# A change to a kernel

A Trainium2 kernel in raw Bass. Each change is traced through the code before it is run; then its result is given, and at the end why.

## The inputs

The reference program's inputs, by name, type and shape:

~~~text
x: float32 [64, 32, 128]
ctx_1024: float32 [64, 257, 128]
L0_xattn_Wv: float32 [128, 128]
L0_xattn_Wk: float32 [128, 128]
L0_xattn_Wq: float32 [128, 128]
L0_xattn_Wo: float32 [128, 128]
L0_xattn_bo: float32 [128]
L0_attn_W_dkv: float32 [128, 32]
L0_attn_W_uk: float32 [32, 512]
L0_attn_W_uv: float32 [32, 512]
L0_attn_W_dq: float32 [128, 64]
L0_attn_W_uq: float32 [64, 512]
L0_attn_W_qr: float32 [64, 256]
L0_attn_W_kr: float32 [128, 32]
L0_attn_W_out: float32 [512, 128]
L0_attn_idx_wq: float32 [128, 256]
L0_attn_idx_wk: float32 [128, 64]
L0_attn_idx_w: float32 [4]
L0_attn_raw_delta: float32 [16]
L0_ffn_w_router: float32 [8, 128]
L0_ffn_w_gate: float32 [8, 352, 128]
L0_ffn_w_up: float32 [8, 352, 128]
L0_ffn_w_down: float32 [8, 128, 352]
~~~

## The kernel

This version passes the check below. Parts that the changes do not touch are left out, as marked.

~~~python
import concourse.bass as bass
from concourse import mybir
from contextlib import ExitStack
import math
F32 = mybir.dt.float32
F32R = mybir.dt.float32r
ALU = mybir.AluOpType
ACT = mybir.ActivationFunctionType
AX = mybir.AxisListType
# ... lines 10 to 17 stand in the diff
NH, DH, DR = 8, 64, 32
CKV, CQ = 32, 64
E, I = 8, 352
TB = 4
U = E * I // 128
PARTS = 3
STARTS = [n for n in range(U) if n == 0 or 128 * n // I != (128 * n - 128) // I or (128 * n + 127) // I != (128 * n - 1) // I]
Q = len(STARTS)
def run_of(n):
    return max(q for q in range(Q) if STARTS[q] <= n)
# ... lines 28 to 31 left out
def bc(ap, shape):
    return ap.broadcast_to(shape)
def f(ap):
# ... lines 35 to 41 stand in the diff
        def sb(name, shape, dt=F32, stack=held):
            return stack.enter_context(nc.sbuf_tensor(name, shape, dt))
        def sem(name):
            return held.enter_context(nc.semaphore(name))
        X = sb("X", [128, T, D])
        I128 = sb("I128", [128, 128])
# ... lines 48 to 55 left out
        WA = sb("WA", [CQ, NH, 2, 32])
        Wvo = sb("Wvo", [128, 2, D])
        cosT = sb("cosT", [128, 16])
        sinT = sb("sinT", [128, 16])
# ... lines 60 to 66 stand in the diff
        GH, GL = sb("GH", [128, U, 128], F32R), sb("GL", [128, U, 128], F32R)
        UH, UL = sb("UH", [128, U, 128], F32R), sb("UL", [128, U, 128], F32R)
        WH, WL = sb("WH", [128, U, D], F32R), sb("WL", [128, U, D], F32R)
# ... lines 70 to 84 stand in the diff
        OT = sb("OT", [128, 128], F32, first)
        WqS, WkS, WvS, WoS = (sb(n, [128, 128], F32, first) for n in ("WqS", "WkS", "WvS", "WoS"))
        boB = sb("boB", [128, D], F32, first)
        HM = sb("HM", [128, G], F32, first)
        small = sb("small", [128, 6, 16], F32, first)
        cpos, spos = sb("cpos", [128, 16], F32, first), sb("spos", [128, 16], F32, first)
# ... lines 91 to 97 stand in the diff
        xl = sb("xl", [128, 2, 128], F32, second)
        xlT = sb("xlT", [128, 2, 128], F32, second)
        cqT = sb("cqT", [CQ, 2, 128], F32, second)
        RR = sb("RR", [128, 2, 9, 32], F32, second)
        AB = sb("AB", [128, 2, 9, 32], F32, second)
        EX = sb("EX", [128, 2, 9, 32], F32, second)
        LG = sb("LG", [128, 2, 9, 32], F32, second)
        SPL = sb("SPL", [128, 2, 9, 2, 16], F32, second)
        MC = sb("MC", [128, 2, 9, 2, 16], F32, second)
        MS = sb("MS", [128, 2, 9, 2, 16], F32, second)
        TT = sb("TT", [128, 2, 10, 2, 32], F32, second)
        XT = sb("XT", [128, 2, 5, 128], F32, second)
        SS = sb("SS", [128, 2, 8, 32], F32, second)
        SD = sb("SD", [128, 2, 8, 32], F32, second)
        SE = sb("SE", [128, 2, 8, 32], F32, second)
        SN = sb("SN", [128, 2, 8, 32], F32, second)
        PTb = sb("PTb", [128, 2, 8, 32], F32, second)
        CKB = sb("CKB", [128, 2, 4, 32], F32, second)
        nm8 = sb("nm8", [128, 2, 8], F32, second)
# ... lines 117 to 131 stand in the diff
        hH, hL = sb("hH", [128, 6, 512], F32R), sb("hL", [128, 6, 512], F32R)
        YS = sb("YS", [128, 512])
        PS = held.enter_context(nc.psum_tensor("PS", [128, 8, 512], F32))
        bank = [PS[:, i, :] for i in range(8)]
        in_x = [sem(f"in_x{n}") for n in range(4)]
        in_ident, in_sa, in_wqk, in_attn, in_moe, in_rot = (sem("in_" + n) for n in ("ident", "sa", "wqk", "attn", "moe", "rot"))
        in_ctx = [sem(f"in_ctx{j}") for j in range(4)]
        ln_step, std_ready, ln_out = sem("ln_step"), sem("std_ready"), sem("ln_out")
        x1_stats, x2_stats = sem("x1_stats"), sem("x2_stats")
        ln_turned, ln_copied = sem("ln_turned"), sem("ln_copied")
        q_ready, q_scaled = sem("q_ready"), sem("q_scaled")
        pad_set = sem("pad_set")
        x_biased = sem("x_biased")
        rot_step, rot_act = sem("rot_step"), sem("rot_act")
        absorbed, absorbed_out = sem("absorbed"), sem("absorbed_out")
        in_sel = sem("in_sel")
# ... lines 148 to 153 stand in the diff
            sem("o_summed"), sem("wo_done"), sem("x1_ready"))
        b = {n: sem("b_" + n) for n in (
            "xl", "turned", "xlT", "cqT", "kv", "q", "rr", "abs", "exp", "ln", "copied", "sp", "mc", "ms",
            "rot", "dup", "T", "xt_a", "xt_v", "s", "ss", "max", "sub", "se", "sum", "inv", "norm", "pt", "pv",
            "os", "o", "x2", "pe_ready", "kr", "ckv", "blocks")}
        c = {n: sem("c_" + n) for n in (
            "xe", "turned", "xeT", "xeH", "xeL", "logits", "tk", "pair", "comb", "combT", "ct", "cbm", "cb",
# ... lines 161 to 168 stand in the diff
            return 2 * i + s - 1
        LN_STEPS = 8
        def finish_norm(v, n):
            done = [LN_STEPS * n]
            def step(ins):
                ins.then_inc(ln_step, 1)
                done[0] += 1
                return done[0]
            half, dif, dev = lnt[:, 0, :], lnt[:, 1, :], lnt[:, 2, :]
# ... lines 178 to 194 left out
        def _(sp):
            sp.dma_start(small[:, 0, :], bc(raw_delta.unsqueeze(0), [128, 16])).then_inc(in_rot, 16)
            for dst, src in ((cpos, cos_pos), (spos, sin_pos), (BM, own_sequence)):
                sp.dma_start(dst[:, :], src).then_inc(in_rot, 16)
# ... lines 199 to 211 stand in the diff
                sp.dma_start(dst, src).then_inc(in_attn, 16)
# ... lines 213 to 218 stand in the diff
            sp.dma_start(UW[:, :, :], w_up).then_inc(in_moe, 16)
            sp.dma_start(DW[:, :, :], w_down).then_inc(in_moe, 16)
            sp.dma_start(wrT[:, :], w_router).then_inc(in_moe, 16)
            sp.dma_start(rank[:, :], expert_rank).then_inc(in_moe, 16)
            with sp.Fori(2, T) as i:
                for j in range(4):
                    load_ctx(4 * i + j, j)
            sp.wait_ge(x1_stats, 2 * T)
            sp.dma_start(SEL[:, :, :], expert_sel).then_inc(in_sel, 16)
            sp.sem_inc(out_free, 1)
            with sp.Fori(0, TB) as tb:
                sp.wait_ge(c["out"], 4 * tb + 4)
                sp.dma_start(out[bass.ds(tb * 512, 512), :].rearrange("(t p) d -> p t d", p=128), OUT[:, :, :]).then_inc(stored, 16)
                sp.wait_ge(stored, 16 * tb + 16)
# ... lines 233 to 252 stand in the diff
                if counts(k):
                    g.wait_ge(o_summed, k)
                g.tensor_tensor(O2[:, :, :], OM[:, 0:2, :], OM[:, 2:4, :], ALU.add).then_inc(o_halved, 1)
                g.wait_ge(o_halved, k + 1)
                if j == 0 and counts(unit):
# ... lines 258 to 268 stand in the diff
            for j in range(4):
                mask_queries(j, j)
            g.wait_ge(ln_out, T)
            for n in range(4):
# ... lines 273 to 278 stand in the diff
                for j in range(4):
                    step(4 * i + j, j, i)
            for k in range(B - 4, B):
                step(k, k % 4, T - 1, True)
            sum_heads(B - 1, 3, T - 1)
            g.wait_ge(in_sel, 16)
            g.tensor_copy(SELr[:, :, :], SEL[:, :, :]).then_inc(sel_ready, 1)
            def first_stage(i):
                for s in range(2):
# ... lines 288 to 291 left out
                    g.tensor_tensor(CKB[:, s, :, :], bc(TT[:, s, 8, 0, :].unsqueeze(1), [128, 4, 32]),
                                    bc(BM[:, :].unsqueeze(2), [128, 4, 32]), ALU.mult).then_inc(b["blocks"], 1)
                for s in range(2):
                    w = first_of(i, s)
                    g.wait_ge(b["sp"], w)
                    full = [128, 9, 2, 16]
                    g.tensor_tensor(MS[:, s, :, :, :], SPL[:, s, :, :, :], bc(sinT[:, :].unsqueeze(1).unsqueeze(1), full), ALU.mult).then_inc(b["ms"], 1)
# ... lines 299 to 314 left out
            def weighted(tb, n):
                q = run_of(n)
                at = U * tb + n
                g.wait_ge(c["cb"], Q * tb + q + 1)
                g.wait_ge(c["hu"], at + 1)
                if counts(at - 1):
# ... lines 321 to 327 stand in the diff
                for n in range(U):
                    weighted(tb, n)
        @block.scalar
        def _(a):
            a.wait_ge(in_rot, 64)
            a.activation(small[:, 1, :], small[:, 0, :], ACT.Exp, scale=-1.0).then_inc(rot_act, 1)
# ... lines 334 to 336 left out
            a.wait_ge(in_wqk, 96)
            root(a, 0)
            def normed_out(n):
                a.wait_ge(ln_turned, n + 1)
                a.activation(XLT[:, 512 * n:512 * n + 512], bank[n][:, :], ACT.Copy).then_inc(ln_copied, 1)
            def scale_queries(n):
# ... lines 343 to 385 stand in the diff
                for j in range(4):
                    step(4 * i + j, j)
            for k in range(B - 4, B):
                step(k, k % 4, True)
            root(a, 1)
            def normed_turned(i):
                for s in range(2):
                    a.wait_ge(b["turned"], first_of(i, s))
                    a.activation(xlT[:, s, :], bank[s][:, 0:128], ACT.Copy).then_inc(b["xlT"], 1)
            def softmax_exp(i):
                for s in range(2):
                    a.wait_ge(b["sub"], second_of(i, s))
                    a.activation(SE[:, s, :, :], SD[:, s, :, :], ACT.Exp, scale=(DH + DR) ** -0.5).then_inc(b["se"], 1)
            def softplus_exp(i):
                for s in range(2):
# ... lines 401 to 403 left out
                    a.activation(RR[:, s, 0:8, :], q[:, :, 1, :], ACT.Copy).then_inc(b["rr"], 1)
# ... lines 405 to 408 left out
                    a.activation(EX[:, s, :, :], AB[:, s, :, :], ACT.Exp, scale=-1.0).then_inc(b["exp"], 1)
            def softplus_log(i):
                for s in range(2):
                    w = first_of(i, s)
                    a.wait_ge(b["exp"], w)
                    a.activation(LG[:, s, :, :], EX[:, s, :, :], ACT.Ln, bias=1.0).then_inc(b["ln"], 1)
                for s in range(2):
                    q = bank[2 + s][:, :].rearrange("p (h c d) -> p h c d", c=2, d=32)
                    a.activation(TT[:, s, 0:8, 0, :], q[:, :, 0, :], ACT.Copy).then_inc(b["copied"], 1)
# ... lines 418 to 457 left out
            def spread(tb, q):
                a.wait_ge(c["cbm"], Q * tb + q + 1)
# ... lines 460 to 462 left out
                a.activation(CB[:, q % 2, :], bank[7][:, :], ACT.Copy).then_inc(c["cb"], 1)
            def hidden_high(tb, n):
# ... lines 465 to 469 left out
                a.activation(hH[:, slot(o), :], hc[:, o % 2, :], ACT.Copy).then_inc(c["hH"], 1)
            def summed(tb):
                a.wait_ge(c["down"], U * tb)
                a.activation(YS[:, :], bank[6][:, :], ACT.Copy).then_inc(c["ys"], 1)
            def block_of(tb, first=False):
                for n in range(U):
                    if n in STARTS and not (first and n == 0):
                        spread(tb, run_of(n))
                    gated(tb, n)
                    if n == 3 and not first:
                        summed(tb)
# ... lines 481 to 487 stand in the diff
                        hidden_high(tb, n)
            block_of(0, True)
            with a.Fori(1, TB) as tb:
# ... lines 491 to 495 left out
        def _(v):
# ... lines 497 to 499 left out
            v.tensor_scalar(sm(1), sm(1), 1.0, None, ALU.add).then_inc(rot_step, 1)
# ... lines 501 to 503 left out
            v.tensor_scalar(sm(2), sm(2), -math.pi, math.pi / 2, ALU.mult, ALU.add).then_inc(rot_step, 1)
            v.wait_ge(rot_step, 3)
            v.scalar_tensor_tensor(out=sm(4), in0=sm(2), scalar=-1.0, in1=sm(2), op0=ALU.mult, op1=ALU.max).then_inc(rot_step, 1)
            v.wait_ge(rot_step, 4)
            v.tensor_scalar(sm(4), sm(4), -1.0, math.pi / 2, ALU.mult, ALU.add).then_inc(rot_step, 1)
            v.wait_ge(rot_act, 3)
            v.scalar_tensor_tensor(out=sm(1), in0=sm(3), scalar=-2.0, in1=sm(5), op0=ALU.mult, op1=ALU.mult).then_inc(rot_step, 1)
            v.scalar_tensor_tensor(out=sm(2), in0=sm(3), scalar=2.0, in1=sm(3), op0=ALU.mult, op1=ALU.mult).then_inc(rot_step, 1)
# ... lines 512 to 514 left out
            v.tensor_tensor(cosT[:, :], cpos[:, :], sm(2), ALU.mult).then_inc(rot_step, 1)
            v.tensor_tensor(sm(0), spos[:, :], sm(1), ALU.mult).then_inc(rot_step, 1)
            v.tensor_tensor(sinT[:, :], spos[:, :], sm(2), ALU.mult).then_inc(rot_step, 1)
            v.tensor_tensor(sm(3), cpos[:, :], sm(1), ALU.mult).then_inc(rot_step, 1)
            v.wait_ge(rot_step, 12)
            v.tensor_tensor(cosT[:, :], cosT[:, :], sm(0), ALU.subtract).then_inc(rot_step, 1)
            v.tensor_tensor(sinT[:, :], sinT[:, :], sm(3), ALU.add).then_inc(rot_step, 1)
            for t in range(T):
                if t % 4 == 0:
                    v.wait_ge(in_x[t // 4], 16)
                v.bn_stats(ST[:, t, :], X[:, t, :]).then_inc(x1_stats, 1)
            v.wait_ge(x1_stats, T)
            finish_norm(v, 0)
            for t in range(T):
                v.tensor_scalar(XL[:, t, :], X[:, t, :], mean[:, t:t + 1], rstd[:, t:t + 1], ALU.subtract, ALU.mult).then_inc(ln_out, 1)
            def maxima(k):
                if counts(4 * k):
                    v.wait_ge(exped, 4 * k)
# ... lines 533 to 590 stand in the diff
            v.tensor_copy(Wvo[:, :, :].rearrange("p r n -> p (r n)"), bank[6][:, 0:256]).then_inc(absorbed_out, 1)
            v.wait_ge(x_biased, 4)
            for k in range(4):
                step(k, k, 0)
            with v.Fori(1, T - 1) as i:
                for j in range(4):
# ... lines 597 to 603 stand in the diff
            finish_norm(v, 1)
            def normed_tiles(i):
                for s in range(2):
                    t = 2 * i + s
                    v.tensor_scalar(xl[:, s, :], X[:, bass.ds(t, 1), :].rearrange("p t d -> p (t d)"),
                                    mean[:, bass.ds(t, 1)], rstd[:, bass.ds(t, 1)], ALU.subtract, ALU.mult).then_inc(b["xl"], 1)
            def centred_scores(i):
                for s in range(2):
# ... lines 612 to 616 left out
                    v.tensor_reduce(nm8[:, s, :], SS[:, s, :, :], AX.X, ALU.max).then_inc(b["max"], 1)
                    v.wait_ge(b["max"], w)
                    v.tensor_tensor(SD[:, s, :, :], SS[:, s, :, :], bc(nm8[:, s, :].unsqueeze(2), [128, 8, 32]), ALU.subtract).then_inc(b["sub"], 1)
# ... lines 620 to 623 left out
            def keys_and_values(i):
                for s in range(2):
                    v.tensor_copy(RR[:, s, 8, :], bank[s][:, 256 + CKV:256 + CKV + DR]).then_inc(b["kr"], 1)
                    v.tensor_copy(TT[:, s, 8:10, 0, :], bc(bank[s][:, 256:256 + CKV].unsqueeze(1), [128, 2, 32])).then_inc(b["ckv"], 1)
            def probabilities(i):
                for s in range(2):
                    w = second_of(i, s)
                    v.wait_ge(b["se"], w)
                    v.tensor_reduce(s8[:, s, :], SE[:, s, :, :], AX.X, ALU.add).then_inc(b["sum"], 1)
# ... lines 633 to 660 left out
            def residual2(i):
                for s in range(2):
                    v.wait_ge(b["o"], second_of(i, s))
                    xt = X[:, bass.ds(2 * i + s - 2, 1), :].rearrange("p t d -> p (t d)")
                    v.tensor_tensor(xt, bank[6 + s][:, 128:256], xt, ALU.add).then_inc(b["x2"], 1)
                for s in range(2):
                    v.wait_ge(b["x2"], second_of(i, s))
                    xt = X[:, bass.ds(2 * i + s - 2, 1), :].rearrange("p t d -> p (t d)")
# ... lines 669 to 701 left out
                v.tensor_scalar(xe[:, t, :], X[:, t, :], mean[:, t:t + 1], rstd[:, t:t + 1], ALU.subtract, ALU.mult).then_inc(c["xe"], 1)
# ... lines 703 to 754 left out
            def result(tb):
                v.wait_ge(c["yT"], tb)
                v.wait_ge(out_free, tb)
                for n in range(4):
                    v.tensor_tensor(OUT[:, n, :], bank[5][:, 128 * n:128 * n + 128],
                                    X[:, bass.ds(4 * (tb - 1) + n, 1), :].rearrange("p t d -> p (t d)"), ALU.add).then_inc(c["out"], 1)
# ... lines 761 to 774 left out
        def _(t):
            t.wait_ge(in_ident, 16)
            def turn_x(n):
                for m in range(4):
                    t.wait_ge(ln_out, 4 * n + m + 1)
                    ins = t.transpose(bank[n][:, 128 * m:128 * m + 128], XL[:, 4 * n + m, :], I128[:, :])
                ins.then_inc(ln_turned, 1)
# ... lines 782 to 789 stand in the diff
            project_queries(3)
            def absorb():
                t.wait_ge(in_attn, 16 * 6)
                for h in range(NH):
                    ins = t.matmul(bank[5][0:CQ, 32 * h:32 * h + 32], uqT[:, h, :], ukT[:, h, :], start=True, stop=True)
                ins.then_inc(absorbed, 1)
                t.wait_ge(v_copied, 2)
                for h in range(NH):
                    hp, r = h // 2, h % 2
                    ins = t.matmul(bank[6][32 * hp:32 * hp + 32, 128 * r:128 * r + 128], uvT[:, h, :], woutS[:, h, :], start=True, stop=True)
                ins.then_inc(absorbed, 1)
            def project_keys(k, j, unit):
                t.wait_ge(in_ctx[j % 4], 16 * (unit + j // 4) + 16)
                if counts(k):
# ... lines 804 to 817 stand in the diff
                t.wait_ge(k_copied, k + 1)
                if counts(4 * k):
# ... lines 820 to 875 stand in the diff
            t.wait_ge(q_scaled, 4)
            score(0, 0)
            project_keys(2, 2, 0)
# ... lines 879 to 883 left out
            with t.Fori(1, T - 1) as i:
                for j in range(4):
                    step(4 * i + j, j, i)
# ... lines 887 to 892 stand in the diff
            def turn_normed(i):
                for s in range(2):
                    t.wait_ge(b["xl"], first_of(i, s))
                    t.transpose(bank[s][:, 0:128], xl[:, s, :], I128[:, :]).then_inc(b["turned"], 1)
            def latent_scores(i):
                for s in range(2):
# ... lines 899 to 902 left out
                    for j in range(4):
                        for r in range(2):
                            rows, q = slice(64 * r, 64 * r + 64), slice(32 * j, 32 * j + 32)
                            ins = t.matmul(bank[4 + 2 * r + s][32 * j:32 * j + 32, 0:128],
                                           XT[rows, s, 4, q], XT[rows, s, 0:4, q], start=True, stop=True)
                    ins.then_inc(b["s"], 1)
# ... lines 909 to 918 left out
            def weigh_compressed(i):
                for s in range(2):
                    t.wait_ge(b["blocks"], second_of(i, s))
                    t.wait_ge(b["pt"], second_of(i, s))
                    for r in range(2):
                        probs = PTb[:, s, 4 * r:4 * r + 4, :].rearrange("p h q -> p (h q)")
                        ins = t.matmul(bank[4 + s][:, 256 + 128 * r:384 + 128 * r], probs,
                                       CKB[:, s, :, :].rearrange("p j d -> p (j d)"), start=True, stop=True)
                    ins.then_inc(b["pv"], 1)
            def latent_out(i):
                for s in range(2):
                    t.wait_ge(b["os"], second_of(i, s))
                    for r in range(2):
                        ins = t.matmul(bank[6 + s][:, 128:256], OS[:, s, r, :], Wvo[:, r, :], start=(r == 0), stop=(r == 1))
                    ins.then_inc(b["o"], 1)
            def turn_rotated(i):
                for s in range(2):
                    t.wait_ge(b["dup"], first_of(i, s))
                    t.wait_ge(b["copied"], first_of(i, s))
                    for n in range(5):
                        src = TT[:, s, 2 * n:2 * n + 2, :, :].rearrange("p h c d -> p (h c d)")
                        dst = bank[2 + s][:, 128 * n:128 * n + 128] if n < 4 else bank[4 + s][:, 128:256]
                        ins = t.transpose(dst, src, I128[:, :])
# ... lines 942 to 965 left out
            def route(n):
                t.wait_ge(c["xeT"], n + 1)
                for m in range(4 * n, 4 * n + 4):
                    ins = t.matmul(bank[4][:, E * m:E * m + E], xeT[:, 128 * m:128 * m + 128], wrT[:, :], start=True, stop=True)
                ins.then_inc(c["logits"], 1)
            for n in range(4):
                for m in range(4):
                    t.wait_ge(c["xe"], 4 * n + m + 1)
                    ins = t.transpose(bank[n][:, 128 * m:128 * m + 128], xe[:, 4 * n + m, :], I128[:, :])
# ... lines 975 to 982 left out
            def gate_and_up(tb, n):
                at = U * tb + n
                xh, xl_ = xeH[:, bass.ds(512 * tb, 512)], xeL[:, bass.ds(512 * tb, 512)]
                for name, wh, wl, bk in (("gate", GH, GL, n % 2), ("up", UH, UL, 2 + n % 2)):
                    if counts(at - 1):
                        t.wait_ge(c["silu"] if name == "gate" else c["hu"], at - 1)
                    for q, (w_, x_) in enumerate(((wh, xh), (wl, xh), (wh, xl_))):
                        ins = t.matmul(bank[bk][:, :], w_[:, n, :], x_, start=(q == 0), stop=(q == 2))
                    ins.then_inc(c[name], 1)
            def down(tb, n):
# ... lines 993 to 998 left out
                for q, (w_, h_) in enumerate(((WH, hH), (WL, hH), (WH, hL))):
                    ins = t.matmul(bank[6][:, :], w_[:, o, :], h_[:, slot(o), :], start=(o == 0 and q == 0),
                                   stop=(o == U - 1 and q == 2))
                ins.then_inc(c["down"], 1)
            def turn_back(tb):
                t.wait_ge(c["ys"], tb)
                t.wait_ge(out_free, tb)
                for n in range(4):
                    ins = t.transpose(bank[5][:, 128 * n:128 * n + 128], YS[:, 128 * n:128 * n + 128], I128[:, :])
                ins.then_inc(c["yT"], 1)
            def block_of(tb, first=False):
                for n in range(U):
# ... lines 1011 to 1013 left out
                    if first and n == 1:
                        t.wait_ge(c["comb"], 5)
                        t.wait_ge(c["zero"], 1)
                        turn_weights(0)
                        turn_weights(1)
                        t.wait_ge(c["ct"], 1)
                        spread(tb, 0)
                    if first and n == 2:
                        for m in (2, 3):
                            t.wait_ge(c["ct"], m - 1)
                            turn_weights(m)
                    if n >= 3 or not first:
                        down(tb, n)
                    if n == 6 and not first:
# ... lines 1028 to 1034 stand in the diff
            t.wait_ge(c["xeL"], 4)
            block_of(0, True)
            with t.Fori(1, TB) as tb:
                block_of(tb)
# ... lines 1039 to 1041 left out
def kernel(x, ctx_1024, L0_xattn_Wv, L0_xattn_Wk, L0_xattn_Wq, L0_xattn_Wo, L0_xattn_bo, L0_attn_W_dkv, L0_attn_W_uk,
           L0_attn_W_uv, L0_attn_W_dq, L0_attn_W_uq, L0_attn_W_qr, L0_attn_W_kr, L0_attn_W_out, L0_attn_idx_wq,
           L0_attn_idx_wk, L0_attn_idx_w, L0_attn_raw_delta, L0_ffn_w_router, L0_ffn_w_gate, L0_ffn_w_up, L0_ffn_w_down):
    import numpy as np
    import concourse.bacc as bacc
    from concourse.bass_utils import run_bass_kernel_spmd
# ... lines 1048 to 1060 stand in the diff
        "w_kv": np.concatenate([a(L0_attn_W_dkv), a(L0_attn_W_kr)], axis=1),
        "w_uqT": a(L0_attn_W_uq).reshape(CQ, NH, DH).transpose(2, 1, 0),
        "w_ukT": a(L0_attn_W_uk).reshape(CKV, NH, DH).transpose(2, 1, 0),
        "w_uvT": a(L0_attn_W_uv).reshape(CKV, NH, DH).transpose(2, 1, 0),
        "w_qr": a(L0_attn_W_qr).reshape(CQ, NH, DR),
        "w_out": a(L0_attn_W_out).reshape(NH, DH, D).transpose(1, 0, 2),
        "raw_delta": a(L0_attn_raw_delta),
        "w_router": a(L0_ffn_w_router).T,
        "w_gate": a(L0_ffn_w_gate).transpose(2, 0, 1).reshape(D, U, 128),
        "w_up": a(L0_ffn_w_up).transpose(2, 0, 1).reshape(D, U, 128),
        "w_down": a(L0_ffn_w_down).transpose(0, 2, 1).reshape(U, 128, D).transpose(1, 0, 2),
        "ident": np.eye(128, dtype=np.float32),
        "head_mask": ((p[:, None] // XD) % G == np.arange(G)[None, :]).astype(np.float32),
        "cos_pos": np.cos(angle).astype(np.float32),
        "sin_pos": np.sin(angle).astype(np.float32),
        "own_sequence": (p[:, None] // L == np.arange(4)[None, :]).astype(np.float32),
        "expert_rank": np.tile(E - np.arange(E, dtype=np.float32), (128, 1)),
        "expert_sel": chosen,
    }
    arrays = {n: np.ascontiguousarray(v) for n, v in arrays.items()}
# ... lines 1081 to 1086 stand in the diff
~~~

## The check

Each version is built for the chip and then run in the instruction-level simulator with its race detector on. The run must end, and the outputs must be finite and agree with the reference within bounds. A version can fail by a data race, a semaphore race, a deadlock, NaN or inf, wrong values, a read of memory that it has not written, or a refusal by the build. The simulator fills memory that was never written with NaN and refuses most reads of bytes that still belong to an earlier tile.

## Change 1, to the kernel above

~~~diff
--- before.py
+++ after.py
@@ -10,8 +10,7 @@
 B, L, D = 64, 32, 128
 S = 257
 SP = 258
-SQ = 260
-KC = SP // 3
+KC = 128
 XH, XD = 16, 8
 G = 4
 T = B * L // 128
@@ -35,7 +34,7 @@
     return ap.bitcast(F32)
 def counts(value):
     return not isinstance(value, int) or value > 0
-def build(nc, x, ctxT, wq, wk, wv, wo, bo, w_dq, w_kv, w_uqT, w_ukT, w_uvT, w_qr, w_out, raw_delta,
+def build(nc, x, ctxT, ctx_last, v_last, wq, wk, wv, wo, bo, w_dq, w_kv, w_uqT, w_ukT, w_uvT, w_qr, w_out, raw_delta,
           w_router, w_gate, w_up, w_down, ident, head_mask, cos_pos, sin_pos, own_sequence, expert_rank, expert_sel, out):
     held = ExitStack()
     with held:
@@ -60,7 +59,7 @@
         BM = sb("BM", [128, 4])
         wrT = sb("wrT", [128, E])
         rank = sb("rank", [128, E])
-        SELr = sb("SELr", [32, Q, 128], F32R)
+        SELr = sb("SELr", [128, Q, 128], F32R)
         GW = sb("GW", [128, U, 128])
         UW = sb("UW", [128, U, 128])
         DW = sb("DW", [128, U, D])
@@ -70,15 +69,20 @@
         first = ExitStack()
         XL = sb("XL", [128, T, D], F32, first)
         XLT = sb("XLT", [128, T * 128], F32, first)
-        CR = sb("CR", [128, 4, SP], F32, first)
-        KS = sb("KS", [128, 2, SP], F32, first)
-        V = sb("V", [KC, 4, 3, D], F32, first)
+        CR = sb("CR", [128, 4, S], F32, first)
+        KS = sb("KS", [128, 2, S], F32, first)
+        V = sb("V", [KC, 4, 2, D], F32, first)
         QM = sb("QM", [128, 4, G, L], F32, first)
-        PR = sb("PR", [128, 2, G, SQ], F32, first)
-        PT = sb("PT", [KC, 3, 512], F32, first)
+        PR = sb("PR", [128, 2, G, SP], F32, first)
+        HALF = sb("HALF", [128, 2, SP // 2], F32, first)
+        PT = sb("PT", [KC, 2, 512], F32, first)
+        CL = sb("CL", [128, B], F32, first)
+        VL = sb("VL", [B, D], F32, first)
+        VLB = sb("VLB", [128, B, D], F32, first)
+        PL = sb("PL", [128, 2, G, L], F32, first)
         nmax = sb("nmax", [128, G], F32, first)
         rsum, rinv = sb("rsum", [128, 2, G], F32, first), sb("rinv", [128, G], F32, first)
-        RI = sb("RI", [128, G, L], F32, first)
+        RI = sb("RI", [128, 2, G, L], F32, first)
         RM = sb("RM", [128, G, L], F32, first)
         OM = sb("OM", [128, G, L], F32, first)
         O2 = sb("O2", [128, 2, L], F32, first)
@@ -91,7 +95,7 @@
         uqT = sb("uqT", [DH, NH, CQ], F32, first)
         ukT = sb("ukT", [DH, NH, CKV], F32, first)
         uvT = sb("uvT", [DH, NH, CKV], F32, first)
-        woutS = PT[0:DH, 0:2, :].rearrange("p a n -> p (a n)").rearrange("p (h d) -> p h d", h=NH)
+        woutS = PT[0:DH, :, :].rearrange("p a n -> p (a n)").rearrange("p (h d) -> p h d", h=NH)
         first.close()
         OUT = sb("OUT", [128, 4, D])
         second = ExitStack()
@@ -117,15 +121,15 @@
         s8 = sb("s8", [128, 2, 8], F32, second)
         r8 = sb("r8", [128, 2, 8], F32, second)
         OS = sb("OS", [128, 2, 2, 128], F32, second)
-        SEL = sb("SEL", [32, Q, 128], F32, second)
+        SEL = sb("SEL", [128, Q, 128], F32, second)
         second.close()
         xe = sb("xe", [128, T, 128])
         xeH, xeL = sb("xeH", [128, T * 128], F32R), sb("xeL", [128, T * 128], F32R)
         tk = sb("tk", [128, 10, T, E])
         tm = sb("tm", [128, 8, T])
         cHi = sb("cHi", [128, T, E], F32R)
-        comb = sb("comb", [128, T, 32])
-        CT = sb("CT", [32, T * 128], F32R)
+        comb = xe
+        CT = sb("CT", [128, T * 128], F32R)
         hidden = sb("hidden", [128, 4, 2, 512])
         CB, sg, hu, hc = (hidden[:, n, :, :] for n in range(4))
         xeT = hidden[:, 2:4, :, :].rearrange("p a b n -> p (a b n)")
@@ -148,6 +152,8 @@
         sel_ready, wqr_in = sem("sel_ready"), sem("wqr_in")
         qm_ready, k_proj, v_proj, k_copied, v_copied = sem("qm_ready"), sem("k_proj"), sem("v_proj"), sem("k_copied"), sem("v_copied")
         scores, max_ready, exped, sums_inv = sem("scores"), sem("max_ready"), sem("exped"), sem("sums_inv")
+        p_halved, p_summed, last_ready = sem("p_halved"), sem("p_summed"), sem("last_ready")
+        in_last, vl_proj, vl_copied, vl_stored, in_vl = (sem(n) for n in ("in_last", "vl_proj", "vl_copied", "vl_stored", "in_vl"))
         p_turned, pt_act, pt_dve, i_spread, r_turned, r_copied = (sem("p_turned"), sem("pt_act"), sem("pt_dve"),
             sem("i_spread"), sem("r_turned"), sem("r_copied"))
         pv_done, o_masked, o_halved, o_summed, wo_done, x1_ready = (sem("pv_done"), sem("o_masked"), sem("o_halved"),
@@ -161,8 +167,6 @@
             "zero", "gate", "up", "silu", "hu", "hc", "hH", "hL", "down", "ys", "yT", "out", "w_hi", "w_lo")}
         stored, out_free = sem("stored"), sem("out_free")
         PAIRS = T // 2
-        def turned_bank(j, ch):
-            return bank[4 + (3 * j + ch) % 2]
         def first_of(i, s):
             return 2 * i + s + 1
         def second_of(i, s):
@@ -199,13 +203,14 @@
             for n in range(4):
                 sp.dma_start(X[:, 4 * n:4 * n + 4, :], x[512 * n:512 * n + 512, :].rearrange("(t p) d -> p t d", p=128)).then_inc(in_x[n], 16)
             sp.dma_start(I128[:, :], ident).then_inc(in_ident, 16)
+            sp.dma_start(CL[:, :], ctx_last).then_inc(in_last, 16)
             for dst, src in ((WqS, wq), (WkS, wk), (WvS, wv), (WoS, wo), (HM, head_mask)):
                 sp.dma_start(dst[:, :], src).then_inc(in_wqk, 16)
             sp.dma_start(boB[:, :], bc(bo.unsqueeze(0), [128, D])).then_inc(in_wqk, 16)
             def load_ctx(k, j):
                 if not isinstance(k, int) or k >= 4:
                     sp.wait_ge(v_proj, k - 3)
-                sp.dma_start(CR[:, j, 0:S], ctxT[:, bass.ds(k * S, S)]).then_inc(in_ctx[j], 16)
+                sp.dma_start(CR[:, j, :], ctxT[:, bass.ds(k * S, S)]).then_inc(in_ctx[j], 16)
             for j in range(4):
                 load_ctx(j, j)
             for dst, src in ((uqT[:, :, :], w_uqT), (ukT[:, :, :], w_ukT), (uvT[:, :, :], w_uvT), (woutS, w_out)):
@@ -213,6 +218,12 @@
             sp.dma_start(WA[:, :, 1, :], w_qr).then_inc(wqr_in, 16)
             sp.dma_start(WkvS[:, :], w_kv).then_inc(in_attn, 16)
             sp.dma_start(WdqS[:, :], w_dq).then_inc(in_attn, 16)
+            sp.wait_ge(vl_copied, 1)
+            sp.dma_start(v_last, VL[:, :]).then_inc(vl_stored, 16)
+            sp.wait_ge(vl_stored, 16)
+            for n in range(4):
+                own = v_last[16 * n:16 * n + 16, :].unsqueeze(0)
+                sp.dma_start(VLB[:, 16 * n:16 * n + 16, :], bc(own, [128, 16, D])).then_inc(in_vl, 16)
             for j in range(4):
                 load_ctx(4 + j, j)
             sp.dma_start(GW[:, :, :], w_gate).then_inc(in_moe, 16)
@@ -233,20 +244,31 @@
                 sp.sem_inc(out_free, 1)
         @block.gpsimd
         def _(g):
-            g.memset(CR[:, :, S:SP], 0.0).then_inc(pad_set, 1)
-            g.memset(PR[:, :, :, S:SQ], 0.0).then_inc(pad_set, 1)
+            g.memset(PR[:, :, :, S:SP], 0.0).then_inc(pad_set, 1)
             queries = XL[:, :, :].rearrange("p t d -> p (t d)")
             def mask_queries(k, j):
                 if counts(4 * k - 12):
                     g.wait_ge(scores, 4 * k - 12)
                 g.tensor_tensor(QM[:, j, :, :], bc(queries[:, bass.ds(k * L, L)].unsqueeze(1), [128, G, L]),
                                 bc(HM[:, :].unsqueeze(2), [128, G, L]), ALU.mult).then_inc(qm_ready, 1)
-            def spread_inverses(k):
+            def halve(k, j):
+                g.wait_ge(exped, 4 * k + 2)
+                if counts(k):
+                    g.wait_ge(p_summed, k)
+                half = SP // 2
+                g.tensor_tensor(HALF[:, :, :], PR[:, j % 2, 0:2, 0:half], PR[:, j % 2, 0:2, half:SP], ALU.add).then_inc(p_halved, 1)
+            def last_key(k, j):
+                g.wait_ge(exped, 4 * k + 4)
+                if counts(k - 1):
+                    g.wait_ge(pv_done, k - 1)
+                own = VLB[:, bass.ds(k, 1), :].rearrange("p b (g d) -> p (b g) d", g=G)
+                g.tensor_tensor(PL[:, j % 2, :, :], own, bc(PR[:, j % 2, :, S - 1:S], [128, G, L]), ALU.mult).then_inc(last_ready, 1)
+            def spread_inverses(k, j):
                 g.wait_ge(sums_inv, k + 1)
-                if counts(k):
-                    g.wait_ge(r_turned, k)
+                if counts(k - 1):
+                    g.wait_ge(r_turned, k - 1)
                 shape = [128, G, 4, XD]
-                g.tensor_tensor(RI[:, :, :].rearrange("p g (h d) -> p g h d", d=XD), bc(BM[:, :].unsqueeze(1).unsqueeze(3), shape),
+                g.tensor_tensor(RI[:, j % 2, :, :].rearrange("p g (h d) -> p g h d", d=XD), bc(BM[:, :].unsqueeze(1).unsqueeze(3), shape),
                                 bc(rinv[:, :].unsqueeze(2).unsqueeze(3), shape), ALU.mult).then_inc(i_spread, 1)
             def sum_heads(k, j, unit):
                 g.wait_ge(o_masked, k + 1)
@@ -258,11 +280,13 @@
                     g.wait_ge(wo_done, unit)
                 g.tensor_tensor(OT[:, L * j:L * j + L], O2[:, 0, :], O2[:, 1, :], ALU.add).then_inc(o_summed, 1)
             def step(k, j, unit, last=False):
-                spread_inverses(k)
+                halve(k, j)
+                last_key(k, j)
+                spread_inverses(k, j)
+                if not last:
+                    mask_queries(k + 4, j)
                 if not isinstance(k, int) or k >= 1:
                     sum_heads(k - 1, (j - 1) % 4, unit - (j == 0))
-                if not last:
-                    mask_queries(k + 4, j)
             g.wait_ge(in_wqk, 96)
             g.wait_ge(in_rot, 64)
             g.wait_ge(q_scaled, 1)
@@ -273,6 +297,8 @@
                 s = slice(4 * n, 4 * n + 4)
                 g.tensor_tensor(X[:, s, :], X[:, s, :], bc(boB[:, :].unsqueeze(1), [128, 4, D]), ALU.add).then_inc(x_biased, 1)
             g.wait_ge(q_scaled, 4)
+            g.wait_ge(in_vl, 64)
+            g.wait_ge(pad_set, 1)
             for k in range(4):
                 step(k, k, 0)
             with g.Fori(1, T - 1) as i:
@@ -321,7 +347,8 @@
                     g.wait_ge(c["hL"], at - 1)
                 g.tensor_tensor(hc[:, n % 2, :], hu[:, n % 2, :], CB[:, q % 2, :], ALU.mult).then_inc(c["hc"], 1)
             g.wait_ge(b["x2"], T)
-            g.memset(comb[:, :, 2 * E:32], 0.0).then_inc(c["zero"], 1)
+            g.wait_ge(c["turned"], 4)
+            g.memset(comb[:, :, 2 * E:128], 0.0).then_inc(c["zero"], 1)
             for n in range(U):
                 weighted(0, n)
             with g.Fori(1, TB) as tb:
@@ -343,43 +370,54 @@
                 a.wait_ge(q_ready, n + 1)
                 a.activation(XL[:, 4 * n:4 * n + 4, :].rearrange("p t d -> p (t d)"), bank[n][:, :], ACT.Copy,
                              scale=XD ** -0.5).then_inc(q_scaled, 1)
+            a.wait_ge(vl_proj, 1)
+            a.activation(VL[:, :], bank[6][0:B, 0:D], ACT.Copy).then_inc(vl_copied, 1)
             normed_out(0)
             for n in range(1, 4):
                 normed_out(n)
                 scale_queries(n - 1)
             scale_queries(3)
+            def k_copy(k, j):
+                a.wait_ge(k_proj, k + 1)
+                if counts(4 * k - 4):
+                    a.wait_ge(scores, 4 * k - 4)
+                a.activation(KS[:, j % 2, :], bank[7][:, 0:S], ACT.Copy).then_inc(k_copied, 1)
             def v_copy(k, j):
                 a.wait_ge(v_proj, k + 1)
                 if counts(k - 3):
                     a.wait_ge(pv_done, k - 3)
-                a.activation(V[:, j, :, :].rearrange("p c d -> p (c d)"), bank[6][0:KC, 0:3 * D], ACT.Copy).then_inc(v_copied, 1)
-            def exps(k, j, groups):
-                if 0 in groups:
-                    if counts(3 * k - 3):
-                        a.wait_ge(p_turned, 3 * k - 3)
-                    if counts(k - 1):
-                        a.wait_ge(sums_inv, k - 1)
-                for gr in groups:
+                a.activation(V[:, j, :, :].rearrange("p c d -> p (c d)"), bank[6][:, 0:2 * D], ACT.Copy).then_inc(v_copied, 1)
+            def exps(k, j):
+                if counts(k - 1):
+                    a.wait_ge(p_turned, 2 * k - 2)
+                    a.wait_ge(p_halved, k - 1)
+                    a.wait_ge(last_ready, k - 1)
+                    a.wait_ge(sums_inv, k - 1)
+                for gr in range(G):
                     a.wait_ge(max_ready, 4 * k + gr + 1)
-                    a.activation(PR[:, j % 2, gr, 0:S], bank[gr][:, 0:S], ACT.Exp, bias=nmax[:, gr:gr + 1],
-                                 accum_out=rsum[:, j % 2, gr:gr + 1]).then_inc(exped, 1)
-            def turned_copy(k, j):
-                a.wait_ge(p_turned, 3 * k + 2)
+                    src, bias = bank[gr][:, 0:S], nmax[:, gr:gr + 1]
+                    if gr < 2:
+                        a.activation(PR[:, j % 2, gr, 0:S], src, ACT.Exp, bias=bias).then_inc(exped, 1)
+                    else:
+                        a.activation(PR[:, j % 2, gr, 0:S], src, ACT.Exp, bias=bias, accum_out=rsum[:, j % 2, gr:gr + 1]).then_inc(exped, 1)
+            def turned_copy(k):
+                a.wait_ge(p_turned, 2 * k + 2)
                 if counts(k):
                     a.wait_ge(pv_done, k)
-                a.activation(PT[:, 1, :], turned_bank(j, 1)[0:KC, :], ACT.Copy).then_inc(pt_act, 1)
+                a.activation(PT[:, 1, :], bank[5][:, :], ACT.Copy).then_inc(pt_act, 1)
             def step(k, j, last=False):
-                more = not last or k + 1 < B
-                if more:
-                    exps(k + 1, j + 1, (0,))
+                if not last or k + 1 < B:
+                    exps(k + 1, j + 1)
+                turned_copy(k)
+                if not last or k + 3 < B:
+                    k_copy(k + 3, j + 3)
                 if not last or k + 2 < B:
                     v_copy(k + 2, (j + 2) % 4)
-                if more:
-                    exps(k + 1, j + 1, (1, 2, 3))
-                turned_copy(k, j)
             for k in range(2):
+                k_copy(k, k)
                 v_copy(k, k)
-            exps(0, 0, (0, 1, 2, 3))
+            exps(0, 0)
+            k_copy(2, 2)
             for k in range(4):
                 step(k, k)
             with a.Fori(1, T - 1) as i:
@@ -481,7 +519,7 @@
                     if first and n in (1, 2):
                         for m in (2 * n - 2, 2 * n - 1):
                             a.wait_ge(c["combT"], m + 1)
-                            a.activation(CT[:, 512 * m:512 * m + 512], bank[4 + m % 2][0:32, :], ACT.Copy).then_inc(c["ct"], 1)
+                            a.activation(CT[:, 512 * m:512 * m + 512], bank[4 + m % 2][:, :], ACT.Copy).then_inc(c["ct"], 1)
                         if n == 1:
                             spread(tb, 0)
                     if n >= 2 or not first:
@@ -533,58 +571,46 @@
                 for gr in range(G):
                     v.wait_ge(scores, 4 * k + gr + 1)
                     v.tensor_reduce(nmax[:, gr:gr + 1], bank[gr][:, 0:S], AX.X, ALU.max, negate=True).then_inc(max_ready, 1)
-            def k_copy(k, j):
-                v.wait_ge(k_proj, k + 1)
-                if counts(4 * k - 4):
-                    v.wait_ge(scores, 4 * k - 4)
-                v.tensor_copy(KS[:, j % 2, :], bank[7][:, 0:SP]).then_inc(k_copied, 1)
-            def inverses_copy(k):
-                v.wait_ge(r_turned, k + 1)
+            def turned_copy(k):
+                v.wait_ge(p_turned, 2 * k + 1)
                 if counts(k):
-                    v.wait_ge(o_masked, k)
-                v.tensor_copy(RM[:, :, :].rearrange("p h q -> p (h q)"), bank[6][:, 384:512]).then_inc(r_copied, 1)
+                    v.wait_ge(pv_done, k)
+                v.tensor_copy(PT[:, 0, :], bank[4][:, :]).then_inc(pt_dve, 1)
             def invert_sums(k, j):
+                v.wait_ge(p_halved, k + 1)
+                v.tensor_reduce(rsum[:, j % 2, 0:2], HALF[:, :, :], AX.X, ALU.add).then_inc(p_summed, 1)
+                v.wait_ge(p_summed, k + 1)
                 v.wait_ge(exped, 4 * k + 4)
                 if counts(k):
                     v.wait_ge(i_spread, k)
                 v.reciprocal(rinv[:, :], rsum[:, j % 2, :]).then_inc(sums_inv, 1)
-            def turned_copy(k, j, ch):
-                v.wait_ge(p_turned, 3 * k + ch + 1)
+            def own_blocks(k):
+                v.wait_ge(r_turned, k + 1)
                 if counts(k):
-                    v.wait_ge(pv_done, k)
-                v.tensor_copy(PT[:, ch, :], turned_bank(j, ch)[0:KC, :]).then_inc(pt_dve, 1)
-            def own_blocks(k):
+                    v.wait_ge(o_masked, k)
+                v.tensor_copy(RM[:, :, :].rearrange("p h q -> p (h q)"), bank[7][:, 0:128]).then_inc(r_copied, 1)
                 v.wait_ge(pv_done, k + 1)
                 v.wait_ge(r_copied, k + 1)
                 if counts(k):
-                    v.wait_ge(o_summed, k)
+                    v.wait_ge(o_halved, k)
                 v.tensor_tensor(OM[:, :, :], bank[7][:, 384:512].rearrange("p (h q) -> p h q", h=G), RM[:, :, :],
                                 ALU.mult).then_inc(o_masked, 1)
             def residual(unit):
                 v.wait_ge(wo_done, unit + 1)
                 xt = X[:, bass.ds(unit, 1), :].rearrange("p t d -> p (t d)")
-                v.tensor_tensor(xt, bank[6][:, 384:512], xt, ALU.add).then_inc(x1_ready, 1)
+                v.tensor_tensor(xt, bank[7][:, 128:256], xt, ALU.add).then_inc(x1_ready, 1)
                 v.wait_ge(x1_ready, unit + 1)
                 v.bn_stats(ST[:, bass.ds(unit, 1), :].rearrange("p t s -> p (t s)"), xt).then_inc(x1_stats, 1)
             def step(k, j, unit, last=False):
-                later = not isinstance(k, int) or k >= 1
-                if later:
-                    turned_copy(k - 1, (j - 1) % 4, 2)
-                if j == 1 and (not isinstance(unit, int) or unit >= 1):
-                    residual(unit - 1)
                 invert_sums(k, j)
                 if not last or k + 1 < B:
                     maxima(k + 1)
-                if later:
+                if not isinstance(k, int) or k >= 1:
                     own_blocks(k - 1)
-                turned_copy(k, j, 0)
-                if not last or k + 3 < B:
-                    k_copy(k + 3, j + 3)
-                inverses_copy(k)
-            k_copy(0, 0)
-            k_copy(1, 1)
+                if j == 1 and (not isinstance(unit, int) or unit >= 1):
+                    residual(unit - 1)
+                turned_copy(k)
             maxima(0)
-            k_copy(2, 2)
             v.wait_ge(absorbed, 1)
             v.tensor_copy(WA[:, :, 0, :], bank[5][0:CQ, 0:NH * 32].rearrange("p (h d) -> p h d", h=NH)).then_inc(absorbed_out, 1)
             v.wait_ge(absorbed, 2)
@@ -597,7 +623,6 @@
                     step(4 * i + j, j, i)
             for k in range(B - 4, B):
                 step(k, k % 4, T - 1, True)
-            turned_copy(B - 1, 3, 2)
             own_blocks(B - 1)
             residual(T - 1)
             v.wait_ge(x1_stats, 2 * T)
@@ -782,8 +807,10 @@
             def project_queries(n):
                 t.wait_ge(ln_copied, n + 1)
                 t.matmul(bank[n][:, :], WqS[:, :], XLT[:, 512 * n:512 * n + 512], start=True, stop=True).then_inc(q_ready, 1)
+            t.wait_ge(in_last, 16)
+            t.wait_ge(in_wqk, 96)
+            t.matmul(bank[6][0:B, 0:D], CL[:, :], WvS[:, :], start=True, stop=True).then_inc(vl_proj, 1)
             turn_x(0)
-            t.wait_ge(in_wqk, 96)
             for n in range(1, 4):
                 turn_x(n)
                 project_queries(n - 1)
@@ -804,14 +831,16 @@
                     t.wait_ge(k_copied, k)
                 if counts(k - 3):
                     t.wait_ge(o_masked, k - 3)
-                t.matmul(bank[7][:, 0:SP], WkS[:, :], CR[:, j % 4, :], start=True, stop=True).then_inc(k_proj, 1)
+                if j == 4 and counts(unit):
+                    t.wait_ge(x1_ready, unit)
+                t.matmul(bank[7][:, 0:S], WkS[:, :], CR[:, j % 4, :], start=True, stop=True).then_inc(k_proj, 1)
             def project_values(k, j):
                 if counts(k):
                     t.wait_ge(v_copied, k)
-                if counts(k - 2):
-                    t.wait_ge(r_copied, k - 2)
-                for ch in range(3):
-                    ins = t.matmul(bank[6][0:KC, D * ch:D * ch + D], CR[:, j, KC * ch:KC * ch + KC], WvS[:, :], start=True, stop=True)
+                else:
+                    t.wait_ge(vl_copied, 1)
+                for ch in range(2):
+                    ins = t.matmul(bank[6][:, D * ch:D * ch + D], CR[:, j, KC * ch:KC * ch + KC], WvS[:, :], start=True, stop=True)
                 ins.then_inc(v_proj, 1)
             def score(k, j):
                 t.wait_ge(qm_ready, k + 1)
@@ -820,56 +849,49 @@
                     t.wait_ge(exped, 4 * k)
                 for gr in range(G):
                     rows = slice(32 * gr, 32 * gr + 32)
-                    t.matmul(bank[gr][:, 0:SP], QM[rows, j % 4, :, :].rearrange("p h q -> p (h q)"), KS[rows, j % 2, :],
+                    t.matmul(bank[gr][:, 0:S], QM[rows, j % 4, :, :].rearrange("p h q -> p (h q)"), KS[rows, j % 2, :],
                              start=True, stop=True).then_inc(scores, 1)
             def turn(k, j, ch):
                 t.wait_ge(exped, 4 * k + 4)
-                if ch == 0:
-                    if counts(k):
-                        t.wait_ge(pt_act, k)
-                elif counts(2 * k + ch - 1):
-                    t.wait_ge(pt_dve, 2 * k + ch - 1)
+                if counts(k):
+                    t.wait_ge(pt_act if ch else pt_dve, k)
                 for gr in range(G):
-                    ins = t.transpose(turned_bank(j, ch)[0:KC, 128 * gr:128 * gr + 128],
+                    ins = t.transpose(bank[4 + ch][:, 128 * gr:128 * gr + 128],
                                       PR[:, j % 2, gr, KC * ch:KC * ch + KC], I128[:, :])
                 ins.then_inc(p_turned, 1)
-            def turn_inverses(k):
+            def turn_inverses(k, j):
                 t.wait_ge(i_spread, k + 1)
-                t.wait_ge(v_copied, min(k + 3, B) if isinstance(k, int) else k + 3)
-                t.transpose(bank[6][:, 384:512], RI[:, :, :].rearrange("p g r -> p (g r)"), I128[:, :]).then_inc(r_turned, 1)
+                t.transpose(bank[7][:, 0:128], RI[:, j % 2, :, :].rearrange("p g r -> p (g r)"), I128[:, :]).then_inc(r_turned, 1)
             def weigh(k, j):
                 t.wait_ge(k_copied, min(k + 4, B) if isinstance(k, int) else k + 4)
                 if counts(k):
                     t.wait_ge(o_masked, k)
+                t.wait_ge(last_ready, k + 1)
+                t.matmul(bank[7][:, 384:512], PL[:, j % 2, :, :].rearrange("p g d -> p (g d)"), I128[:, :], start=True, stop=False)
                 t.wait_ge(pt_act, k + 1)
-                t.wait_ge(pt_dve, 2 * k + 2)
-                for ch in range(3):
+                t.wait_ge(pt_dve, k + 1)
+                for ch in range(2):
                     for gr in range(G):
                         ins = t.matmul(bank[7][32 * gr:32 * gr + 32, 384:512], V[:, j, ch, 32 * gr:32 * gr + 32],
-                                       PT[:, ch, 128 * gr:128 * gr + 128], start=(ch == 0), stop=(ch == 2))
+                                       PT[:, ch, 128 * gr:128 * gr + 128], start=False, stop=(ch == 1))
                 ins.then_inc(pv_done, 1)
             def project_out(unit):
                 t.wait_ge(o_summed, 4 * unit + 4)
-                t.wait_ge(r_copied, min(4 * unit + 5, B) if isinstance(unit, int) else 4 * unit + 5)
-                t.matmul(bank[6][:, 384:512], OT[:, :], WoS[:, :], start=True, stop=True).then_inc(wo_done, 1)
+                t.matmul(bank[7][:, 128:256], OT[:, :], WoS[:, :], start=True, stop=True).then_inc(wo_done, 1)
             def step(k, j, unit, last=False):
                 if not last or k + 1 < B:
                     score(k + 1, j + 1)
-                if not last or k + 2 < B:
-                    if j == 1 and (not isinstance(unit, int) or unit >= 1):
-                        t.wait_ge(x1_ready, unit)
-                    project_values(k + 2, (j + 2) % 4)
                 if not isinstance(k, int) or k >= 1:
                     weigh(k - 1, (j - 1) % 4)
+                    turn_inverses(k - 1, (j - 1) % 4)
+                    if j == 1 and (not isinstance(unit, int) or unit >= 1):
+                        project_out(unit - 1)
                 turn(k, j, 0)
                 turn(k, j, 1)
+                if not last or k + 2 < B:
+                    project_values(k + 2, (j + 2) % 4)
                 if not last or k + 3 < B:
                     project_keys(k + 3, j + 3, unit)
-                turn(k, j, 2)
-                turn_inverses(k)
-                if j == 0 and (not isinstance(unit, int) or unit >= 1):
-                    project_out(unit - 1)
-            t.wait_ge(pad_set, 2)
             for k in range(2):
                 project_keys(k, k, 0)
                 project_values(k, k)
@@ -887,6 +909,7 @@
             for k in range(B - 4, B):
                 step(k, k % 4, T - 1, True)
             weigh(B - 1, 3)
+            turn_inverses(B - 1, 3)
             project_out(T - 1)
             t.wait_ge(wqr_in, 16)
             t.wait_ge(x1_ready, T)
@@ -1028,7 +1051,7 @@
                         turn_back(tb)
             def turn_weights(m):
                 for n in range(4):
-                    ins = t.transpose(bank[4 + m % 2][0:32, 128 * n:128 * n + 128], comb[:, 4 * m + n, :], I128[:, :])
+                    ins = t.transpose(bank[4 + m % 2][:, 128 * n:128 * n + 128], comb[:, 4 * m + n, :], I128[:, :])
                 ins.then_inc(c["combT"], 1)
             t.wait_ge(c["w_lo"], PARTS * E)
             t.wait_ge(sel_ready, 1)
@@ -1048,13 +1071,14 @@
     a = lambda v: np.asarray(v)
     p = np.arange(128)
     angle = (p[:, None] % L) * (1.0 / 10000.0 ** (2.0 * np.arange(16) / DR))[None, :]
-    chosen = np.zeros((32, Q, 128), np.float32)
+    chosen = np.zeros((128, Q, 128), np.float32)
     for q, n in enumerate(STARTS):
         e = (128 * n + p) // I
         chosen[e, q, p] = chosen[E + e, q, p] = 1.0
     arrays = {
         "x": a(x).reshape(B * L, D),
         "ctxT": a(ctx_1024).transpose(2, 0, 1).reshape(D, B * S),
+        "ctx_last": a(ctx_1024)[:, S - 1, :].T,
         "wq": a(L0_xattn_Wq).T, "wk": a(L0_xattn_Wk).T, "wv": a(L0_xattn_Wv).T, "wo": a(L0_xattn_Wo).T,
         "bo": a(L0_xattn_bo),
         "w_dq": a(L0_attn_W_dq),
@@ -1081,6 +1105,7 @@
     nc = bacc.Bacc("TRN2", target_bir_lowering=False, num_devices=1)
     aps = {n: nc.dram_tensor(n, v.shape, mybir.dt.from_np(v.dtype), kind="ExternalInput").ap() for n, v in arrays.items()}
     aps["out"] = nc.dram_tensor("out", (B * L, D), F32, kind="ExternalOutput").ap()
+    aps["v_last"] = nc.dram_tensor("v_last", (B, D), F32, kind="Internal").ap()
     build(nc, **aps)
     r = run_bass_kernel_spmd(nc, [arrays], core_ids=[0])
     return r.results[0]["out"].reshape(B, L, D)
~~~

### Trace

1. Hunks in order:
 - Constants: KC becomes 128, SQ goes, SP=258 stays as PR's width.
 - `build` signature: adds `ctx_last`, `v_last`.
 - SELr, SEL and CT grow to 128 partitions; `comb = xe`.
 - `first` pool: new HALF, CL, VL, VLB, PL; V and PT lose a chunk; RI gets two slots.
 - Semaphores: p_halved, p_summed, last_ready, in_last, vl_proj, vl_copied, vl_stored, in_vl.
 - sync: CL load, VL to DRAM and back as VLB.
 - gpsimd: halve, last_key, new order in `step`, later memset of comb.
 - scalar: VL copy, k_copy moved here, no accumulator for groups 0 and 1, turned_copy on bank 5.
 - vector: turned_copy on bank 4; p_summed; RM copy from `bank[7][:, 0:128]`; residual from `bank[7][:, 128:256]`.
 - tensor: vl_proj in bank 6; inverses and output projection move from bank 6 to bank 7; PL seeds the sum; step reordered.
 - Host: selection matrix and the two DRAM arrays.

2. Space, bytes per partition. Held before `first`, printed: X 8192, I128 512, WA 2048, Wvo 1024, cosT+sinT 128, BM+wrT+rank 80, SELr with Q=14 7168, GW/UW/DW 33792, six halves 67584; total 120528. `first`: XL+XLT 16384, CR 4112, KS 2056, V 4096, QM 2048, PR 8256, HALF 1032, PT 4096, CL 256, VL 512, VLB 32768, PL 1024, nmax/rsum/rinv 64, RI 1024, RM+OM 1024, O2 256, OT 512, four weights 2048, boB 512, HM 16, small 384, cpos+spos 128, uqT/ukT/uvT 4096; total 86704. Sum 207232. The Trainium skill's SBUF page gives 224 less 16, about 208 KiB, 212992 bytes. Lines 48 to 55 hold small tables left out, and about 5,600 bytes remain for them. The later layout (OUT, xe, xeH, xeL, tk, tm, cHi, CT, hidden, hH, hL, YS) adds 83968, which is less. It likely fits.

3. VL chain: tensor `vl_proj` waits in_last 16 and in_wqk 96. Scalar copies bank 6 rows 0 to 63 after vl_proj 1. Sync waits vl_copied 1, stores, waits vl_stored 16, then issues four loads; gpsimd waits `in_vl, 64`, which is all four in full. `project_values(0)` takes the `else` and waits vl_copied 1. Each reader is covered.

4. Last key: PL[p,g,d] = V_last[32g+d] * PR[p,g,256]. The matmul with I128 gives row 32g+d, column p, the layout of `bank[7][32 * gr:32 * gr + 32, 384:512]`. It has start=True over four quadrants, then the eight others add with start=False. No other bank 7 start lies between them on the tensor queue. Values are right.

5. Sums: HALF adds columns 0..128 to 129..257; column 257 is the memset pad, awaited by `pad_set, 1`. Groups 2 and 3 use accum_out over 257. Reciprocal waits p_summed k+1 and exped 4k+4. PR slot reuse by exps(k+1) waits p_turned 2k, p_halved k, last_ready k, sums_inv k, which cover every reader of block k-1.

6. Deadlock, middle k: tensor runs score(k+1), weigh(k-1), turn_inverses(k-1), turn(k), project_values(k+2), project_keys(k+3). The last waits o_masked k, from own_blocks(k-1), whose needs r_turned k and pv_done k come earlier on the queue. Scalar waits k_proj k+4 and then v_proj k+3, both issued without needing its own later copies. gpsimd sum_heads(k-1) needs o_masked k; project_out(u-1) needs o_summed 4u, done in gpsimd step 4u. No cycle.

7. comb over xe: is xe still wanted when comb is written? The memset waits `c["turned"], 4`, all 16 transposes. Vector's writes of columns 0 to 15 are in omitted lines, but they rest on logits, made from xeT and thus after those transposes. Closed as far as printed.

8. Bank 7, keys against the rest. weigh(k-1) waits k_copied k+3, so keys through k+2 have been read. project_keys(k+3) waits o_masked k, so RM's copy and OM's read for k-1 are over. With j=1 it also waits x1_ready u, after residual(u-1). Closed in loop trips.

9. Bank 7, project_out. Take u=1, k=5, j=1. Tensor issues weigh(4), then turn_inverses(4), which increments r_turned to 5, then project_out(0):
 `t.wait_ge(o_summed, 4 * unit + 4)`, value 4, then a write of `bank[7][:, 128:256]`.
Vector in own_blocks(4): `v.wait_ge(r_turned, k + 1)`, value 5, then a read of `bank[7][:, 0:128]`, then of `bank[7][:, 384:512]`. Does anything order the write with those reads? o_summed 4 comes from sum_heads(3), which needs o_masked 4, from own_blocks(3). It says nothing of own_blocks(4). The removed `t.wait_ge(r_copied, ... 4*unit+5)` was what held project_out behind the copy of the fifth inverses. Nor does vector wait for wo_done before own_blocks; that wait is in residual, afterwards.

10. Columns are disjoint, so bytes do not clash. But the two accesses are a tensor write and a vector read on one bank, all four quadrants. The Trainium skill's PSUM page says that different addresses in the same bank and quadrant still collide, raise an error and mostly spoil the reader's data. On timing: once r_turned is 5 and o_summed already 4, both can start at once. The pair recurs for each u from 1 to 15.

11. Last trips: step k=61, j=1 skips project_keys(64), and with it the x1_ready wait. weigh(61) in step 62 waits k_copied 64, o_masked 61 and last_ready 62, then its PL matmul writes bank 7. residual(14), reading bank 7, follows own_blocks(60) on vector and is not covered by o_masked 61; the pt_dve 62 wait comes only after the PL matmul. This is a second unordered pair on the bank.

12. Other banks: bank 4 goes tensor, vector, guarded by pt_dve k; bank 5 tensor, scalar, by pt_act k; bank 6 by v_copied. PT writes wait pv_done k. RI's slot waits r_turned k-1. How absorb's banks 5 and 6 are released is in omitted lines 879 to 883 and not guessed at.

13. Ranking: the project_out pair at k=5 comes first, on the ordinary schedule, then the tail pair of step 11. Space, values and progress hold. The remaining doubt is whether the checker counts disjoint columns of one bank as a conflict; the check lists bank conflicts. The forecast is a data race on PSUM bank 7.

Verdict before the run: it fails with a data race (chance of passing: 25 in 100).

### Result

The version failed with a data race.

~~~text
PsumBankConflict: PSUM bank conflict (core 0): DVE READ(PS) and the earlier PE WRITE(PS) both use PSUM bank 7, partitions 0-31, and nothing orders them: the earlier instruction is PE instruction #178 and engine DVE is only synchronized with PE instructions through #177.
Prior Instruction I-3354 :  PE Matmult wait:S[o_summed]>=R[PE_tmp_3351] out=[dt.float32@PS_set+3712:[[4096, 128], [1, 128]]] in=[dt.float32@WoS_set:[[128, 128], [1, 128]], dt.float32@OT_set:[[128, 128], [1, 128]]] start_tensor_calc=True stop_tensor_calc=True tile_size=(128, 128) tile_position=(0, 0)  update:S[wo_done]++1
Current Instruction I-2041 : DVE TensorCopy wait:S[o_masked]>=R[DVE_tmp_1963] out=[dt.float32@RM_set:[[128, 128], [1, 128]]] in=[dt.float32@PS_set+3584:[[4096, 128], [1, 128]]]  update:S[r_copied]++1
~~~

## Trying a fix

Step 9 found it: PE #178 is `project_out` on `bank[7][:, 128:256]`, and the DVE read at +3584 is the RM copy. Waiting in `project_out` for `o_masked` 4 * unit + 5 covers both vector reads. Step 11's pair also needs `x1_ready` before `weigh(61)`.

~~~diff
--- before.py
+++ after.py
@@ -878,4 +878,5 @@
             def project_out(unit):
                 t.wait_ge(o_summed, 4 * unit + 4)
+                t.wait_ge(o_masked, min(4 * unit + 5, B) if isinstance(unit, int) else 4 * unit + 5)
                 t.matmul(bank[7][:, 128:256], OT[:, :], WoS[:, :], start=True, stop=True).then_inc(wo_done, 1)
             def step(k, j, unit, last=False):
@@ -883,4 +884,6 @@
                     score(k + 1, j + 1)
                 if not isinstance(k, int) or k >= 1:
+                    if last and j == 2:
+                        t.wait_ge(x1_ready, unit)
                     weigh(k - 1, (j - 1) % 4)
                     turn_inverses(k - 1, (j - 1) % 4)
~~~

At j=1 own_blocks(k - 1) precedes the residual on vector, and its needs pv_done and r_turned are issued before project_out, so the new wait closes no cycle. For the last unit min gives 64. In step 62 x1_ready 15 needs only wo_done 15 from step 61. No space changes. The main risk is a fault in left-out lines, such as the release of banks 5 and 6 or the comb writes. Chance of passing: 82 in 100.

The patched version passed the check.

The run confirms that the patched version passes; it was not run on a chip. The patch cures the fault: the projection's write now follows both vector reads, and `o_summed` is still needed for `OT`. It gives up the overlap of the projection, and the tensor work queued behind it, with `own_blocks`. Neither hunk was tested alone.

## Why change 1 failed

Before the change the shared place was `bank[6][:, 384:512]`, and `t.wait_ge(r_copied, ...)` with 4*unit+5 held the projection back. The deciding rule is on the Trainium skill's PSUM page: two engines in one bank and quadrant collide even at disjoint columns. It reports an error and mostly wrong data for colliding readers, so on a chip the vector read could come back wrong when the two overlap; this was not run on one.

The trace in hindsight. Steps 9 and 10 decided it and hold: step 9 found the pair, step 10 supplied the bank rule. One clause is false: step 13 says that the check lists bank conflicts, but the printed check names data races and semaphore races and no bank conflict; the forecast does not rest on it, since the result counts the bank conflict as a data race. The message settles step 13's doubt: disjoint columns of one bank do count. Step 11's second pair, `residual(14)` against `weigh(61)`, is unordered by the printed waits but was not the one reported; the patched version closes it with the `x1_ready` wait. The recounted space sums hold: 120528 + 86704 = 207232, leaving about 5,600, and 83968 for the later layout. Steps 2, 7 and 12 leaned partly on left-out lines.

To carry over. When a result moves to another PSUM bank, check every other engine's access to that bank in the quadrants that the result covers, disjoint columns included, and check which increment on the tensor queue releases the reader before a later write to the same bank. Repeat this for the last trips, where a skipped call takes its waits with it.
